# A change to a kernel

A Trainium2 kernel in raw Bass. Each change is traced through the code before it is run; then its result is given, and at the end why.

## The inputs

From the reference program:

~~~python
kernel_name = 'mk_perceiver_d1_seqx_r4_5a2f39'
~~~

The reference program's inputs, by name, type and shape:

~~~text
x: float32 [2, 256, 512]
ctx_2048: float32 [2, 4096, 512]
itok_BxS_0_1023: int32 [2, 256]
L0_xattn_W_kvc: float32 [512, 128]
L0_xattn_W_dq: float32 [512, 192]
L0_xattn_W_uq: float32 [192, 2048]
L0_xattn_W_qr: float32 [192, 1024]
L0_xattn_W_uk: float32 [128, 2048]
L0_xattn_W_kr: float32 [128, 64]
L0_xattn_W_uv: float32 [128, 2048]
L0_xattn_W_o: float32 [2048, 512]
L0_attn_Wq: float32 [512, 1024]
L0_attn_Wk: float32 [512, 512]
L0_attn_Wv: float32 [512, 512]
L0_attn_Wo: float32 [1024, 512]
L0_ffn_w_gate: float32 [1408, 512]
L0_ffn_w_up: float32 [1408, 512]
L0_ffn_w_down: float32 [512, 1408]
L0_ffn_up_reorder_index: int32 [512]
L0_ffn_down_reorder_index: int32 [1408]
~~~

## The kernel

This version passes the check below. Parts that the changes do not touch are left out, as marked.

~~~python
from contextlib import ExitStack
import numpy as np
import concourse.bass as bass
from concourse import mybir
F32 = mybir.dt.float32
BF16 = mybir.dt.bfloat16
I32 = mybir.dt.int32
U32 = mybir.dt.uint32
ALU = mybir.AluOpType
ACT = mybir.ActivationFunctionType
AX = mybir.AxisListType
P = 128
B, S, D = 2, 256, 512
LK = 4096
NT = B * S // P
TPB = S // P
DC = D // P
H, HD, KVC, QC, R = 16, 128, 128, 192, 64
QLO, QHI = P, QC - P
LOOKBACK = 8
WIN = LOOKBACK + 1
GQ = P // H
NG = P // GQ
GK = WIN * GQ
GN = 96
# ... lines 26 to 28 left out
NH, NKV, AD = 16, 8, 64
# ... lines 30 to 32 left out
VW = 66
FI = 1408
NB = FI // P
# ... lines 36 to 38 left out
NPC = NB + D // P
THALF = [(0, 6), (6, 5)]
ROUND = 1.5 * 2.0 ** 14
# ... lines 42 to 49 stand in the diff
class Banks:
    def __init__(self, tensors, done, read):
        self.tensors, self.done, self.read = tensors, done, read
        self.n, self.n_done, self.n_read = 0, [0] * len(tensors), [0] * len(tensors)
        self.slots = {}
    def take(self, key):
        assert key not in self.slots, key
        i = self.n % len(self.tensors)
        self.n += 1
        free = (self.read[i], self.n_read[i])
        self.n_done[i] += 1
        self.n_read[i] += 1
        s = Slot(self.tensors[i], free, (self.done[i], self.n_done[i]), (self.read[i], self.n_read[i]))
        self.slots[key] = s
        return s
class Own:
    def __init__(self, sem):
        self.sem, self.n = sem, 0
    def inc(self, ins):
        self.n += 1
        ins.then_inc(self.sem, 1)
# ... lines 71 to 81 left out
def turned(ti, point):
    def out(t, place):
        return [j // 3 - 1 for j in qsteps(t, place) if j and j % 3 == 0]
    if point == 0:
        return out(ti - 1, 9)[1:] + out(ti - 1, 10)[1:] if ti else []
    if point == 5:
        return (out(ti, 9) + out(ti, 10))[:1]
    return [p for place in {1: (0, 1), 2: (2, 3), 3: (4, 5), 4: (6, 7, 8)}[point] for p in out(ti, place)]
# ... lines 90 to 93 left out
class Arena:
    def __init__(self, nc, at):
        self.nc, self.at = nc, at
    def put(self, name, shape, dt=F32):
        size = int(np.prod(shape[1:])) * (2 if dt == BF16 else 4)
        t = self.nc.alloc_sbuf_tensor_at(name, shape, dt, offset=self.at)
        self.at += (size + 31) // 32 * 32
        return t
def build(nc, a, out):
    with ExitStack() as es:
        T, A, V, G, SP = nc.tensor, nc.scalar, nc.vector, nc.gpsimd, nc.sync
        def sem(name):
            return es.enter_context(nc.semaphore(name))
        banks = Banks([es.enter_context(nc.psum_tensor(f"ps{i}", [P, 512], F32)) for i in range(7)],
                      [sem(f"s_ps_done{i}") for i in range(7)], [sem(f"s_ps_read{i}") for i in range(7)])
        obank = Banks([es.enter_context(nc.psum_tensor("psO", [P, 512], F32))], [sem("s_po_done")], [sem("s_po_read")])
        at, ot_at = banks.slots, obank.slots
        m = Arena(nc, (nc.sbuf_base + 31) // 32 * 32)
        ident, identb = m.put("ident", [P, P]), m.put("identb", [P, P], BF16)
        x1, tab = m.put("x1", [P, NT * D]), m.put("tab", [P, NT * P])
        half, st, st_s = m.put("half", [P, 1]), m.put("st", [P, 12]), m.put("st_s", [P, 12])
        hN, hT = m.put("hN", [P, D]), m.put("hT", [P, D])
        segi = m.put("segi", [P, NT], I32)
        seg, beg, upos, bstart = (m.put(n, [P, NT]) for n in ("seg", "beg", "upos", "bstart"))
        idxc, idxr, di = m.put("idxc", [P, NT], I32), m.put("idxr", [P, NT], I32), m.put("di", [P, NB], I32)
        wsc = m.put("wsc", [P, 2 * NB + D // P])
        wst = [m.put(f"wst{i}", [P, 6]) for i in range(3)]
        tri = m.put("tri", [P, P])
# ... lines 122 to 160 stand in the diff
        xf, xm, xq, xqT = m.put("xf", [P, D]), m.put("xm", [P, D], BF16), m.put("xq", [P, D], BF16), m.put("xqT", [P, D], BF16)
        assert m.at <= at_fold
        m = Arena(nc, at_fold)
        wq = m.put("wq", [P, DC * NH * AD])
        assert m.at <= at_vo
        m = Arena(nc, at_vo)
        wao = m.put("wao", [P, 8 * D])
        wsg, wsu, wsd = m.put("wsg", [P, FI]), m.put("wsu", [P, FI]), m.put("wsd", [P, D])
# ... lines 169 to 185 left out
        v1 = [m.put(f"v{i}", [P, NKV * VW]) for i in range(NT)]
        g, t = [m.put(f"g{i}", [P, FW]) for i in range(2)] + [g2, g3], m.put("t", [P, FI])
# ... lines 188 to 190 left out
        qrows = nc.dram_tensor("q_rows", (NB, P, 2 * D), BF16).ap()
        qdown = nc.dram_tensor("q_down", (DC, P, FI), BF16).ap()
        scales = nc.dram_tensor("q_scales", (2 * NB + D // P, P), F32).ap()
# ... lines 194 to 200 stand in the diff
        s_var, s_rstd, s_hN = sem("s_var"), sem("s_rstd"), sem("s_hN")
# ... lines 202 to 208 stand in the diff
        s_xtop, s_xmag, s_xq = sem("s_xtop"), sem("s_xmag"), sem("s_xq")
        s_silu, s_gated = sem("s_silu"), sem("s_gated")
        s_ttop, s_tmag, s_tq, s_ot = sem("s_ttop"), sem("s_tmag"), sem("s_tq"), sem("s_ot")
        dve, act = Own(sem("s_dve_own")), Own(sem("s_act_own"))
        def take(key, ring=banks):
            ps = ring.take(key)
# ... lines 215 to 246 stand in the diff
            for k in range(DC):
                ins = T.transpose(ps.t[:, k * P:(k + 1) * P], hN[:, k * P:(k + 1) * P], ident[:])
            ins.then_inc(ps.done[0], 1)
        def pe_window_transposes(ti, s):
            for jj in range(3):
                ps = take(("wt", ti, 3 * s + jj))
                for k in range(DC):
                    o = (3 * s + jj) * D + k * P
                    ins = T.transpose(ps.t[:, k * P:(k + 1) * P], cg[:, o:o + P], ident[:])
                ins.then_inc(ps.done[0], 1)
        def pe_key_latents(ti, s):
            ps = take(("kl", ti, s))
            for jj in range(3):
                T.wait_ge(*at["wt", ti, 3 * s + jj].read)
            cb = ct[(3 * ti + s) % 2]
            matmuls([(ps.t[:, 0:3 * P], [(wkvc[:, k * KVC:(k + 1) * KVC], cb[:, k * 3 * P:(k + 1) * 3 * P])
# ... lines 263 to 268 stand in the diff
            for h in range(H):
                if turn and h == H // 2:
                    pe_turn(turned(ti + 1, 4))
                ins = T.matmul(po.t[:], ov[:, h, :], vo[:, h * D:(h + 1) * D], start=h == 0, stop=h == H - 1)
            ins.then_inc(po.done[0], 1)
            if turn:
                pe_turn(turned(ti + 1, 5))
        def pe_turn(pieces):
            for p in pieces:
                T.wait_ge(s_wout, p + 1)
                T.wait_ge(s_identb, 1)
                for n, (o, blocks) in enumerate(halves(p)):
                    ps = take(("wq", p, n))
                    pb = ps.t[:].bitcast(BF16)
                    for j in range(blocks):
                        ins = T.transpose(pb[:, j * P:(j + 1) * P], wm[p % 3][:, (o + j) * P:(o + j + 1) * P], identb[:])
                    ins.then_inc(ps.done[0], 1)
        def pe_cross(ti):
            T.wait_ge(ld["cg"], 16 * (ti + 1))
            pe_window_transposes(ti, 0)
            for s in range(3):
                if s < 2:
                    pe_window_transposes(ti, s + 1)
                else:
                    pe_h_transpose(("hT", ti), s_hN, ti)
                if ti == 0 and s == 0:
                    T.wait_ge(ld["wkvc"], 16)
# ... lines 296 to 301 stand in the diff
                for jj in range(3):
                    ins = T.transpose(ps.t[:, jj * P:(jj + 1) * P], rt[:, (3 * s + jj) * P:(3 * s + jj + 1) * P], ident[:])
                ins.then_inc(ps.done[0], 1)
# ... lines 305 to 328 stand in the diff
                ps = take(("kr", ti, s))
                T.wait_ge(*at["kl", ti, s].read)
                matmuls([(ps.t[:, 0:3 * P], [(wkr[:], kc[:, s * 3 * P:(s + 1) * 3 * P])])]).then_inc(ps.done[0], 1)
            pe_turn(turned(ti, 2))
            for n in range(4):
                ps = take(("qT", ti, n))
                T.wait_ge(s_qn, 2 * ti + n // 2 + 1)
                for i in range(4):
                    ins = T.transpose(ps.t[:, i * P:(i + 1) * P], qn[:, (4 * n + i) * P:(4 * n + i + 1) * P], ident[:])
                ins.then_inc(ps.done[0], 1)
            for n in range(4):
                ps = take(("kn", ti, n))
                for i in range(4):
                    g = 4 * n + i
                    ins = T.transpose(ps.t[0:GK, i * P:(i + 1) * P], kc[:, g * GK:(g + 1) * GK], ident[:])
                ins.then_inc(ps.done[0], 1)
            pe_turn(turned(ti, 3))
            for n in range(4):
                T.wait_ge(*at["qa", ti, n].read)
                T.wait_ge(*at["qT", ti, n].read)
            for s in range(3):
                T.wait_ge(*at["kr", ti, s].read)
# ... lines 351 to 357 stand in the diff
                          [(eg[:, g % (NG // MB) * P:(g % (NG // MB) + 1) * P], msk[:, g // (NG // MB) * GN:(g // (NG // MB) + 1) * GN]),
                           (qa[:, g * P:(g + 1) * P], kc[:, g * GK:g * GK + GN]),
                           (qr[:, g * P:(g + 1) * P], kr[:, g * GK:g * GK + GN])])
                         for i, g in enumerate(range(4 * n, 4 * n + 4))]).then_inc(ps.done[0], 1)
            if ti == NT - 1:
# ... lines 363 to 368 stand in the diff
            for n in range(4):
                if n < 3:
                    pe_weights_transposed(ti, n + 1)
                ps = take(("oc", ti, n))
# ... lines 373 to 376 left out
        def pe_weights_transposed(ti, n):
            ps = take(("pT", ti, n))
            T.wait_ge(s_prob, 4 * ti + n + 1)
            for i in range(4):
                ins = T.transpose(ps.t[0:GK, i * P:(i + 1) * P], pr[n][:, i * GK:(i + 1) * GK], ident[:])
            ins.then_inc(ps.done[0], 1)
        def pe_project_queries(i, n):
# ... lines 384 to 386 left out
            matmuls([(ps.t[:], [(hT[:, k * P:(k + 1) * P], wq[:, k * 1024 + n * 512:k * 1024 + (n + 1) * 512])
                                for k in range(DC)])]).then_inc(ps.done[0], 1)
        def pe_project_keys(i):
# ... lines 390 to 393 left out
            matmuls([(ps.t[:], [(hT[:, k * P:(k + 1) * P], wk[:, k * 512:(k + 1) * 512]) for k in range(DC)])]).then_inc(ps.done[0], 1)
        def pe_project_values(i):
# ... lines 396 to 398 left out
            matmuls([(ps.t[:], [(hT[:, k * P:(k + 1) * P], wv[:, k * 512:(k + 1) * 512]) for k in range(DC)])]).then_inc(ps.done[0], 1)
        def pe_project_transposes(i):
            for n in range(2):
                ps = take(("skT", i, n))
                T.wait_ge(s_sn, 3 * i + 1)
                for j in range(4):
                    ins = T.transpose(ps.t[:, j * P:(j + 1) * P], kn2[:, (4 * n + j) * P:(4 * n + j + 1) * P], ident[:])
                ins.then_inc(ps.done[0], 1)
            for n in range(2):
                ps = take(("sqT", i, n))
                T.wait_ge(s_sn, 3 * i + n + 2)
                for j in range(4):
                    ins = T.transpose(ps.t[:, j * P:(j + 1) * P], sn[:, (4 * n + j) * P:(4 * n + j + 1) * P], ident[:])
                ins.then_inc(ps.done[0], 1)
# ... lines 413 to 444 left out
        def pe_attention_transposes(i):
            for n in range(2):
                ps = take(("yT", i, n))
                T.wait_ge(*at["y", i, 3].read)
                for j in range(4):
                    ins = T.transpose(ps.t[:, j * P:(j + 1) * P], yn[:, (4 * n + j) * P:(4 * n + j + 1) * P], ident[:])
                ins.then_inc(ps.done[0], 1)
        def pe_attention_out(i):
# ... lines 453 to 457 left out
            matmuls([(ps.t[:], [(yT[:, k * P:(k + 1) * P], wao[:, k * D:(k + 1) * D]) for k in range(8)])]).then_inc(ps.done[0], 1)
        def pe_x_transposes(i):
# ... lines 460 to 462 left out
            for k in range(DC):
                ins = T.transpose(pb[:, k * P:(k + 1) * P], xq[:, k * P:(k + 1) * P], identb[:])
            ins.then_inc(ps.done[0], 1)
        def pe_ffn_in(i):
            for c in range(NCH):
                o, n = chunk(c)
                for key, qw in (("pg", qwg), ("pu", qwu)):
                    ps = take((key, i, c))
                    T.wait_ge(*at["xq", i].read)
                    if i == 0 and c == 0:
                        T.wait_ge(ld["qwg" if key == "pg" else "qwu"], 16)
                    wv_ = qw[:].rearrange("p (c k f) -> p c k f", c=NB, k=DC)
                    matmuls([(ps.t[:, 0:n], [(xqT[:, k * P:(k + 1) * P], wv_[:, o // P:(o + n) // P, k, :])
                                             for k in range(DC)])]).then_inc(ps.done[0], 1)
        def pe_t_transposes(i):
            for n, (o, blocks) in enumerate(THALF):
# ... lines 479 to 481 left out
                for j in range(blocks):
                    ins = T.transpose(pb[:, j * P:(j + 1) * P], tq[:, (o + j) * P:(o + j + 1) * P], identb[:])
                ins.then_inc(ps.done[0], 1)
        def pe_ffn_out(i):
            po = take(("pd", i), obank)
# ... lines 487 to 489 left out
                T.wait_ge(*at["tq", i, n].read)
            wv_ = qwd[:].rearrange("p (c k f) -> p c k f", c=DC, k=NB)
# ... lines 492 to 503 stand in the diff
            pe_project_queries(0, 0)
            pe_project_queries(0, 1)
            pe_project_values(0)
            pe_h_transpose(("shT", 1), s_hN_s, 1)
            pe_turn(turned(NT, 0))
            pe_output_projection(NT - 1, False)
# ... lines 510 to 574 left out
            pe_t_transposes(3)
            pe_ffn_out(3)
# ... lines 577 to 582 stand in the diff
                    cb = ct[(3 * ti + m // 3) % 2]
                    if 3 * ti + m // 3 >= 2:
# ... lines 585 to 587 left out
                    copy_out(cb[:].rearrange("p (k j q) -> p k j q", k=DC, j=3)[:, :, m % 3, :], ps,
                             ps.t[:].rearrange("p (k q) -> p k q", k=DC))
                if m == 4:
                    act_turned(turned(ti, 0))
# ... lines 592 to 597 stand in the diff
                    if ti:
                        A.wait_ge(*at["kr", ti - 1, s].read)
                    copy_out(rtT[:].rearrange("p (g j q) -> p j g q", g=NG, j=WIN)[:, 3 * s:3 * s + 3], ps,
# ... lines 601 to 620 stand in the diff
            act_turned(turned(ti, 3))
            act_quant(qtops(ti, 5))
            for n in range(4):
                A.wait_ge(*at["sc", ti, n].read)
                A.activation(pr[n][:], pr[n][:], ACT.Exp, scale=XSCALE).then_inc(s_exp, 1)
                if n:
                    act_quant(qtops(ti, 5 + n))
            if ti == NT - 1:
                A.wait_ge(*at["qc", NT - 1].done)
# ... lines 630 to 669 left out
        def act_unit(i, u):
            no = unit_no(i, u)
            x = px[no % 3]
            if no == 0:
                A.wait_ge(*ot_at["xo", NT - 1].done)
# ... lines 675 to 697 left out
        def act_silu(i):
            for c in range(NCH):
                n = chunk(c)[1]
                A.wait_ge(*at["pg", i, c].read)
                A.activation(g[c][:, 0:n], g[c][:, 0:n], ACT.Silu).then_inc(s_silu, 1)
        def act_t_magnitude(i):
# ... lines 704 to 706 left out
            for o, blocks in THALF:
                e = slice(o * P, (o + blocks) * P)
                A.activation(tm[:, e], t[:, e], ACT.Abs, scale=ts[i % 2][:, 4:5]).then_inc(s_tmag, 1)
        def act_t_transposed(i):
            if i:
                A.wait_ge(*ot_at["pd", i - 1].done)
            for n, (o, blocks) in enumerate(THALF):
# ... lines 714 to 725 stand in the diff
            act_project_values(0)
            act_turned(turned(NT, 0))
# ... lines 728 to 773 left out
        def copy_in(dst, ps, src):
            V.wait_ge(*ps.done)
            V.tensor_copy(dst, src).then_inc(ps.read[0], 1)
# ... lines 777 to 799 left out
        def dve_indices():
# ... lines 801 to 810 left out
            dve.inc(V.tensor_tensor(upos[:], seg[:], beg[:], ALU.subtract))
            V.wait_ge(ld["ident"], 16)
# ... lines 813 to 818 stand in the diff
                    xin = x1[:, ti * D:(ti + 1) * D]
                    if ti:
                        V.wait_ge(*at["hT", ti - 1].done)
                    else:
                        V.wait_ge(ld["x1"], 16)
                    dve_layer_norm(xin, st, hN, s_var, s_rstd, s_hN, ti)
                if s < 3:
                    for m in range(3 * s, 3 * s + 3):
                        if not on_act("wt", m):
# ... lines 828 to 831 left out
                            copy_in(ct[(3 * ti + s) % 2][:].rearrange("p (k j q) -> p k j q", k=DC, j=3)[:, :, m % 3, :], ps,
                                    ps.t[:].rearrange("p (k q) -> p k q", k=DC))
                if s:
                    ps = at["kl", ti, s - 1]
                    if ti:
                        V.wait_ge(*at["kn", ti - 1, 3].done)
                    copy_in(kc[:, 0:NG * GK].rearrange("p (g j q) -> p j g q", g=NG, j=WIN)[:, 3 * s - 3:3 * s], ps,
# ... lines 839 to 844 stand in the diff
            uc = upos[:, ti:ti + 1]
            V.tensor_scalar(mtmp[:, 0:GK], pat[:, GK:], uc, NEG, ALU.is_gt, ALU.mult)
            dve.inc(V.tensor_scalar(mtmp[:, GK:], pat[:, GK:], uc, -float(LOOKBACK), ALU.subtract, ALU.is_lt))
            V.wait_ge(dve.sem, dve.n)
            dve.inc(V.scalar_tensor_tensor(mtmp[:, GK:], mtmp[:, GK:], NEG, mtmp[:, 0:GK], ALU.mult, ALU.add))
            V.wait_ge(dve.sem, dve.n)
            if ti == 0:
                V.wait_ge(s_zero, 1)
            for b in range(MB):
                r = slice(b * P // MB, (b + 1) * P // MB)
                ins = V.tensor_tensor(msk[r, b * GN:b * GN + GK], mtmp[r, GK:], pat[r, 0:GK], ALU.add)
            ins.then_inc(s_msk, 1)
            for s in range(3):
                if not on_act("rt", s):
                    ps = at["rt", ti, s]
                    copy_in(rtT[:].rearrange("p (g j q) -> p j g q", g=NG, j=WIN)[:, 3 * s:3 * s + 3], ps,
                            ps.t[:, 0:3 * P].rearrange("p (j g q) -> p j g q", j=3, g=NG))
            if ti == 0:
                V.wait_ge(ld["tab"], 16)
            for n in range(2):
                if 2 * ti + n:
                    V.wait_ge(s_qn, 2 * ti + n)
                dve_rope(at["qr", ti, n], 8, tab[:, ti * P:ti * P + AD], tab[:, ti * P + AD:ti * P + 2 * AD], ra, rb, s_rot)
# ... lines 868 to 874 stand in the diff
                V.wait_ge(*at["rt", ti, s].read)
                V.wait_ge(*ps.done)
                rv = rtT[:, s * 3 * P:(s + 1) * 3 * P]
                V.tensor_tensor(kr[:, s * 3 * P:(s + 1) * 3 * P], ps.t[:, 0:3 * P], rv, ALU.mult).then_inc(ps.read[0], 1)
            for n in range(4):
                if not on_act("qT", n):
                    ps = at["qT", ti, n]
                    copy_in(by_hq(qr, 4 * n, 4), ps, ps.t[:].rearrange("p (h q) -> p h q", h=4))
# ... lines 883 to 885 left out
            for n in range(4):
                p, s, ps = pr[n], sm[n], at["sc", ti, n]
                sv = ps.t[:, 0:4 * GN].rearrange("p (g k) -> p g k", g=4)[:, :, 0:GK]
                pv = p[:].rearrange("p (g k) -> p g k", g=4)
# ... lines 890 to 894 left out
                V.tensor_tensor(pv, sv, s[:, 0:4].unsqueeze(2).to_broadcast([P, 4, GK]), ALU.subtract).then_inc(ps.read[0], 1)
                dve_quant(ti, 6 + n)
                V.wait_ge(s_exp, 4 * ti + n + 1)
                dve.inc(V.tensor_reduce(s[:, 4:8], pv, AX.X, ALU.add))
                V.wait_ge(dve.sem, dve.n)
                V.reciprocal(s[:, 8:12], s[:, 4:8]).then_inc(s_rec, 1)
# ... lines 901 to 946 left out
        def dve_self_norm(i):
            if i:
                V.wait_ge(*at["shT", i - 1].done)
            else:
                V.wait_ge(*at["hT", NT - 1].done)
# ... lines 952 to 1078 left out
            V.wait_ge(*po.read)
            V.tensor_tensor(ot[:], ot[:], xin, ALU.add).then_inc(s_ot, 1)
        def vector_program():
# ... lines 1082 to 1097 stand in the diff
            dve_self_rope(0, 1)
            dve_self_rope(0, 2)
            dve_self_norm(1)
            dve_output_projection(NT - 1)
# ... lines 1102 to 1168 left out
        def pool_rstd(st, var, rstd, no):
            G.wait_ge(var, no + 1)
            G.tensor_tensor(st[:, 9:10], st[:, 8:9], half[:], ALU.pow).then_inc(rstd, 1)
        def pool_gather(ti):
            if ti == 0:
                G.wait_ge(s_idx, 2)
            else:
                G.wait_ge(*at["wt", ti - 1, 8].done)
            G.indirect_dma_start(cg[:], None, a["ctx"].rearrange("b s d -> (b s) d"),
                                 bass.IndirectOffsetOnAxis(ap=idxc[:, ti:ti + 1], axis=0)).then_inc(ld["cg"], 16)
            if ti:
                G.wait_ge(*at["rt", ti - 1, 2].done)
            G.indirect_dma_start(rt[:], None, a["ktab"],
                                 bass.IndirectOffsetOnAxis(ap=idxr[:, ti:ti + 1], axis=0)).then_inc(ld["rt"], 16)
        def pool_rope(ps, dst, ra_, rb_, first, rot, made):
            av = ra_[:].rearrange("p (h d) -> p h d", h=8)
            bv = rb_[:].rearrange("p (h d) -> p h d", h=8)
            G.wait_ge(rot, 2 * first)
            G.wait_ge(*ps.read)
            G.tensor_tensor(dst.rearrange("p (h c d) -> p h c d", h=8, c=2), av.unsqueeze(2).to_broadcast([P, 8, 2, AD]),
# ... lines 1189 to 1194 stand in the diff
                pool_quant(ti, place)
            for n in range(2):
                if ti:
                    G.wait_ge(*at["qT", ti - 1, 3].done)
                pool_rope(at["qr", ti, n], qn[:, n * 1024:(n + 1) * 1024], ra, rb, 2 * ti + n + 1, s_rot, s_qn)
            pool_quant(ti, 4)
            pool_quant(ti, 5)
            for n in range(4):
                pv = pr[n][:].rearrange("p (g k) -> p g k", g=4)
                G.wait_ge(s_rec, 4 * ti + n + 1)
                G.tensor_tensor(pv, pv, sm[n][:, 8:12].unsqueeze(2).to_broadcast([P, 4, GK]), ALU.mult).then_inc(s_prob, 1)
            for place in range(6, 11):
                pool_quant(ti, place)
        def pool_rows(p):
            if p >= 3:
                G.wait_ge(s_wout, p - 2)
            else:
                G.wait_ge(ld["di"], 16)
            G.indirect_dma_start(wr[p % 3][:, 0:2 * D], None, a["w_gu"],
                                 bass.IndirectOffsetOnAxis(ap=di[:, p:p + 1], axis=0)).then_inc(ld_wr[p % 3], 16)
# ... lines 1215 to 1218 left out
        def pool_self_rope(i, n):
# ... lines 1220 to 1223 left out
            G.wait_ge(s_srot, 2 * j + 2)
            G.wait_ge(*ps.read)
            if n == 0:
                if i:
                    G.wait_ge(*at["skT", i - 1, 1].done)
                G.tensor_tensor(kn2[:].rearrange("p (h c d) -> p h c d", h=8, c=2), av.unsqueeze(2).to_broadcast([P, 8, 2, AD]),
                                bv.unsqueeze(2).to_broadcast([P, 8, 2, AD]), ALU.add).then_inc(s_sn, 1)
            else:
                if i:
                    G.wait_ge(*at["sqT", i - 1, n - 1].done)
                G.tensor_tensor(sn[:, (n - 1) * 512:n * 512], sa[j % 2][:], sbb[j % 2][:], ALU.add).then_inc(s_sn, 1)
        def pool_mask(i, u):
            no = unit_no(i, u)
            G.wait_ge(s_px, no + 1)
            if no == 0:
                G.wait_ge(ld["tri"], 16)
            if i % TPB:
                x = px[no % 3][:].rearrange("p (h k q) -> p h k q", k=2, q=P)[:, :, 1, :]
                G.tensor_tensor(x, x, tri[:].unsqueeze(1).to_broadcast([P, 4, P]), ALU.mult).then_inc(s_tri, 1)
            else:
                x = px[no % 3][:].rearrange("p (h q) -> p h q", q=P)
                G.tensor_tensor(x, x, tri[:].unsqueeze(1).to_broadcast([P, 8, P]), ALU.mult).then_inc(s_tri, 1)
# ... lines 1246 to 1264 stand in the diff
            G.wait_ge(*at["kn", NT - 1, 3].done)
            for v in v1:
                ins = G.memset(v[:].rearrange("p (x w) -> p x w", w=VW)[:, :, AD:], 1.0)
            ins.then_inc(s_v1, 1)
# ... lines 1269 to 1299 left out
        def sp_down(p):
            SP.wait_ge(s_wout, p - 2)
            r = (p - NB) * P
            SP.dma_start(wr[p % 3][:], a["w_down"][r:r + P, :]).then_inc(ld_wd[p % 3], 16)
        def sp_piece(p):
# ... lines 1305 to 1307 left out
            for n in range(len(halves(p))):
                SP.wait_ge(*at["wq", p, n].read)
            if p < NB:
# ... lines 1311 to 1341 stand in the diff
            SP.wait_ge(*at["wt", NT - 1, 8].done)
            SP.dma_start(wk[:].rearrange("p (k n) -> p k n", k=DC), a["Wk"].rearrange("(k p) n -> p k n", p=P)).then_inc(ld["wk"], 16)
            SP.wait_ge(*at["rt", NT - 1, 2].done)
            SP.dma_start(wv[:].rearrange("p (k n) -> p k n", k=DC), a["Wv"].rearrange("(k p) n -> p k n", p=P)).then_inc(ld["wv"], 16)
            sp_piece(11)
            SP.wait_ge(*at["qa", NT - 1, 3].done)
            SP.dma_start(wq[:].rearrange("p (k n) -> p k n", k=DC), a["Wq"].rearrange("(k p) n -> p k n", p=P)).then_inc(ld["wq"], 16)
# ... lines 1349 to 1355 left out
            SP.wait_ge(*at["sc", NT - 1, 3].done)
            for j, (w, name) in enumerate(((qwg, "qwg"), (qwu, "qwu"))):
                SP.dma_start(w[:].rearrange("p (c f) -> p c f", c=NB), qrows[:, :, j * D:(j + 1) * D].rearrange("c p f -> p c f")).then_inc(ld[name], 16)
            SP.dma_start(qwd[:].rearrange("p (c f) -> p c f", c=DC), qdown.rearrange("c p f -> p c f")).then_inc(ld["qwd"], 16)
            SP.wait_ge(*ot_at["xo", NT - 1].done)
# ... lines 1361 to 1365 left out
            SP.dma_start(wsd[:], scales[2 * NB:, :].rearrange("c p -> (c p)").unsqueeze(0).to_broadcast([P, D])).then_inc(ld["wsd"], 16)
# ... lines 1367 to 1369 left out
            SP.wait_ge(stored, 16 * NT)
# ... lines 1371 to 1416 left out
~~~

## The check

Each version is built for the chip and then run in the instruction-level simulator with its race detector on. The run must end, and the outputs must be finite and agree with the reference within bounds. A version can fail by a data race, a semaphore race, a deadlock, NaN or inf, wrong values, a read of memory that it has not written, or a refusal by the build. The simulator fills memory that was never written with NaN and refuses most reads of bytes that still belong to an earlier tile. The race detector takes semaphore waits and drains, with what follows from them, as order. Queue order serves between TensorE's matmuls and transposes, except in the row-tile case below; on another engine it does not order a compute instruction's write after an earlier compute instruction's read, whatever the distance. It also counts as data races, when nothing orders them, two engines on one PSUM bank and 32-partition quadrant, reads included; two matmuls from different row tiles of one tiling mode into one bank and quadrant; and two Pool instructions in which different Q7 cores both read or both write the same 16 partitions, the cores being counted from each operand's start partition. A wait on an engine's compute instruction covers its earlier compute instructions. Most reads of SBUF or PSUM bytes last written under another tensor's name are refused, padding included.

## Change 1, to the kernel above

~~~diff
--- before.py
+++ after.py
@@ -42,8 +42,11 @@
 FP8_MAX = 448.0
 EPS = 1e-5
 HG = 4
+NP = H // 2
+NHG = H // HG
+PW = 3 * P
 SMALL = 19264
-QSTEPS = [[1, 1, 1, 1, 1, 1, 0, 0, 0, 0, 0]] + [[1, 1, 1, 0, 1, 1, 1, 1, 1, 0, 5]] * 2 + [[1, 1, 1, 0, 1, 1, 1, 1, 1, 0, 6]]
+QSTEPS = [[0, 0, 0, 0, 1, 1, 1, 1, 1, 1, 0]] + [[1, 1, 1, 0, 1, 1, 1, 1, 1, 0, 5]] * 2 + [[1, 1, 1, 0, 1, 1, 1, 1, 1, 0, 6]]
 class Slot:
     def __init__(self, t, free, done, read):
         self.t, self.free, self.done, self.read = t, free, done, read
@@ -122,39 +125,51 @@
         at_rows = m.at
         cg, rt = m.put("cg", [P, WIN * D]), m.put("rt", [P, WIN * 2 * R])
         at_quant = m.at
-        wr = [m.put(f"wr{i}", [P, FI]) for i in range(3)]
+        wr = [m.put("wr0", [P, FI])]
+        at_wr1 = m.at
+        wr.append(m.put("wr1", [P, FI]))
+        at_wr2 = m.at
+        wr.append(m.put("wr2", [P, FI]))
         wm = [m.put(f"wm{i}", [P, FI], BF16) for i in range(2)]
         at_fold = m.at
-        g_lo, g_hi = m.put("g_lo", [P, H * KVC]), m.put("g_hi", [P, H * KVC])
+        gq, uq_hi = m.put("gq", [P, NP * PW]), m.put("uq_hi", [P, NP * P])
         at_vo = m.at
         vo = m.put("vo", [P, H * D])
         at_small = m.at
-        wqr_lo, wqr_hi = m.put("wqr_lo", [P, H * R]), m.put("wqr_hi", [P, H * R])
-        wdq, wkvc, wkr = m.put("wdq", [P, DC * QC]), m.put("wkvc", [P, DC * KVC]), m.put("wkr", [P, 2 * R])
+        wqr_lo, wqr_hi = m.put("wqr_lo", [P, H * R]), m.put("wqr_hi", [P, H * R // 2])
+        wdq, wkvc, wkr = m.put("wdq", [P, DC * 2 * P]), m.put("wkvc", [P, DC * KVC]), m.put("wkr", [P, 2 * R])
         pat, mtmp = m.put("pat", [P, 2 * GK]), m.put("mtmp", [P, 2 * GK])
         msk = m.put("msk", [P, MB * GN], BF16)
         wm.append(m.put("wm2", [P, FI], BF16))
         m.at = at_small + SMALL
         at_tiles = m.at
         kn = m.put("kn", [P, NG * KVC])
+        at_pt = m.at
         pt = [m.put(f"pt{i}", [P, 4 * P]) for i in range(2)]
         pr = [m.put(f"pr{i}", [P, 4 * GK]) for i in range(4)]
         sm = [m.put(f"sm{i}", [P, 12]) for i in range(4)]
+        at_oc = m.at
         oc = m.put("oc", [P, P * H])
         at_scores = m.at
         qc = m.put("qc", [P, 2 * P])
         ct = [m.put(f"ct{i}", [P, DC * 3 * P]) for i in range(2)]
-        kc, kr = m.put("kc", [P, NG * GK + GN - GK]), m.put("kr", [P, NG * GK + GN - GK])
+        kc = m.put("kc", [P, NG * GK + GN - GK])
+        at_kr = m.at
+        kr = m.put("kr", [P, NG * GK + GN - GK])
         rtT = m.put("rtT", [P, WIN * P])
+        at_qa = m.at
         qa, qr, qn = (m.put(n, [P, P * H]) for n in ("qa", "qr", "qn"))
         ra, rb = m.put("ra", [P, 512]), m.put("rb", [P, 512])
         eg = m.put("eg", [P, NG // MB * P], BF16)
         assert m.at <= nc.sbuf_usable_end
-        m = Arena(nc, at_tiles)
-        wset = [dict(uq_lo=m.put(f"uq_lo{s}", [P, HG * HD]), uq_hi=m.put(f"uq_hi{s}", [QHI, HG * HD]),
-                     uk=m.put(f"uk{s}", [KVC, HG * HD]), uv=m.put(f"uv{s}", [KVC, HG * HD]),
-                     wo=m.put(f"wo{s}", [HD, HG * D])) for s in range(2)]
-        tw = [m.put(f"tw{i}", [P, 2 * P + QC]) for i in range(2)]
+        uq_lo = Arena(nc, at_tiles).put("uq_lo", [P, H * HD])
+        uk, uv = Arena(nc, at_pt).put("uk", [KVC, H * HD]), Arena(nc, at_oc).put("uv", [KVC, H * HD])
+        m = Arena(nc, at_qa)
+        wo = [m.put(f"wo{g}", [HD, HG * D]) for g in range(NHG - 1)] + [Arena(nc, at_kr).put("wo3", [HD, HG * D])]
+        m = Arena(nc, at_wr2)
+        tw = [m.put(f"tw{i}", [P, PW + 2 * P]) for i in range(2)]
+        m = Arena(nc, at_wr1)
+        uvT = [m.put(f"uvT{i}", [P, HG * HD]) for i in range(2)]
         m = Arena(nc, at_rows)
         wk, wv = m.put("wk", [P, DC * NKV * AD]), m.put("wv", [P, DC * NKV * AD])
         qwu, qwd = m.put("qwu", [P, DC * FI], BF16), m.put("qwd", [P, NB * D], BF16)
@@ -194,7 +209,7 @@
         ld = {n: sem("s_ld_" + n) for n in (
             "ident", "segi", "bstart", "pat", "wdq", "x1", "tab", "wkvc", "wkr", "wqr", "wq", "wk", "wv", "wao", "tri", "cg", "rt", "di",
             "qwg", "qwu", "qwd", "wsg", "wsu", "wsd")}
-        ld_w = [{n: sem(f"s_ld_{n}{s}") for n in ("uq_lo", "uq_hi", "uk", "uv", "wo")} for s in range(2)]
+        ld_w = [{n: sem(f"s_ld_{n}{g}") for n in ("uq_lo", "uq_hi", "uk", "uv", "wo")} for g in range(NHG)]
         ld_wr, ld_wd = [sem(f"s_ld_wr{i}") for i in range(3)], [sem(f"s_ld_wd{i}") for i in range(3)]
         put_wb, put_sc = [sem(f"s_put_wb{i}") for i in range(3)], sem("s_put_sc")
         stored = sem("s_stored")
@@ -202,7 +217,7 @@
         s_var_s, s_rstd_s, s_hN_s = sem("s_var_s"), sem("s_rstd_s"), sem("s_hN_s")
         s_var_f, s_rstd_f, s_xscale = sem("s_var_f"), sem("s_rstd_f"), sem("s_xscale")
         s_idx, s_eg, s_zero, s_msk, s_qn = sem("s_idx"), sem("s_eg"), sem("s_zero"), sem("s_msk"), sem("s_qn")
-        s_rot, s_exp, s_rec, s_prob, s_qcz = sem("s_rot"), sem("s_exp"), sem("s_rec"), sem("s_prob"), sem("s_qcz")
+        s_rot, s_exp, s_rec, s_prob = sem("s_rot"), sem("s_exp"), sem("s_rec"), sem("s_prob")
         s_identb, s_v1, s_srot, s_sn = sem("s_identb"), sem("s_v1"), sem("s_srot"), sem("s_sn")
         s_px, s_tri = sem("s_px"), sem("s_tri")
         s_wtop, s_wmag, s_wadd, s_wout, s_wsc = (sem(n) for n in ("s_wtop", "s_wmag", "s_wadd", "s_wout", "s_wsc"))
@@ -215,32 +230,57 @@
             if ps.free[1]:
                 T.wait_ge(*ps.free)
             return ps
-        def by_hq(buf, h0, n):
-            return buf[:].rearrange("p (q h) -> p h q", h=H)[:, h0:h0 + n, :]
+        def by_hq(buf, h0, n, step=1):
+            return buf[:].rearrange("p (q h) -> p h q", h=H)[:, h0:h0 + (n - 1) * step + 1:step, :]
+        def gq_lo(h):
+            return gq[:, h // 2 * PW + h % 2 * P:h // 2 * PW + (h % 2 + 1) * P]
+        def gq_hi(h):
+            return gq[h % 2 * QHI:(h % 2 + 1) * QHI, h // 2 * PW + 2 * P:(h // 2 + 1) * PW]
         def matmuls(parts):
             for o, terms in parts:
                 for n, (l, rh) in enumerate(terms):
                     ins = T.matmul(o, l, rh, start=n == 0, stop=n == len(terms) - 1)
             return ins
-        def pe_head_transposes(h):
-            s, e, r = h // HG % 2, h % HG * HD, h // HG // 2 + 1
-            ps = take(("tr", h))
-            for k, o, n in (("uq_lo", 0, P), ("uq_hi", P, QHI), ("uk", QC, P), ("uv", QC + P, P)):
-                if h % HG == 0:
-                    T.wait_ge(ld_w[s][k], 16 * r)
-                ins = T.transpose(ps.t[:, o:o + n], wset[s][k][:, e:e + HD], ident[0:n, 0:n])
+        def pe_query_transposes(j):
+            g = 2 * j // HG
+            ps = take(("uq", j))
+            for i, k in enumerate(("uq_lo", "uq_lo", "uq_hi")):
+                if 2 * j % HG == 0 and i != 1:
+                    T.wait_ge(ld_w[g][k], 16 if k == "uq_lo" else 32)
+                src = uq_lo[:, (2 * j + i) * HD:(2 * j + i + 1) * HD] if i < 2 else uq_hi[:, j * P:(j + 1) * P]
+                ins = T.transpose(ps.t[:, i * P:(i + 1) * P], src, ident[:])
             ins.then_inc(ps.done[0], 1)
-        def pe_head_fold(h):
-            s, e, r = h // HG % 2, h % HG * D, h // HG // 2 + 1
-            t = tw[h % 2]
-            pg = take(("g", h))
-            T.wait_ge(*at["tr", h].read)
-            matmuls([(pg.t[:, 0:P], [(t[:, 0:P], t[:, QC:QC + P])]),
-                     (pg.t[0:QHI, P:2 * P], [(t[:, P:QC], t[:, QC:QC + P])])]).then_inc(pg.done[0], 1)
-            pv = take(("vo", h))
-            if h % HG == 0:
-                T.wait_ge(ld_w[s]["wo"], 16 * r)
-            matmuls([(pv.t[:], [(t[:, QC + P:QC + 2 * P], wset[s]["wo"][:, e:e + D])])]).then_inc(pv.done[0], 1)
+            ps = take(("uk", j))
+            if 2 * j % HG == 0:
+                T.wait_ge(ld_w[g]["uk"], 16)
+            for i in range(2):
+                ins = T.transpose(ps.t[:, i * P:(i + 1) * P], uk[:, (2 * j + i) * HD:(2 * j + i + 1) * HD], ident[:])
+            ins.then_inc(ps.done[0], 1)
+        def pe_query_fold(j):
+            t = tw[j % 2]
+            ps = take(("g", j))
+            T.wait_ge(*at["uq", j].read)
+            T.wait_ge(*at["uk", j].read)
+            for i in range(2):
+                T.matmul(ps.t[:, i * P:(i + 1) * P], t[:, i * P:(i + 1) * P], t[:, PW + i * P:PW + (i + 1) * P], start=True, stop=True)
+            for i in range(2):
+                ins = T.matmul(ps.t[i * QHI:(i + 1) * QHI, 2 * P:PW], t[:, 2 * P + i * QHI:2 * P + (i + 1) * QHI],
+                               t[:, PW + i * P:PW + (i + 1) * P], start=True, stop=True, tile_position=(0, i * QHI))
+            ins.then_inc(ps.done[0], 1)
+        def pe_value_transposes(g):
+            ps = take(("uv", g))
+            T.wait_ge(ld_w[g]["uv"], 16)
+            for i in range(HG):
+                h = g * HG + i
+                ins = T.transpose(ps.t[:, i * P:(i + 1) * P], uv[:, h * HD:(h + 1) * HD], ident[:])
+            ins.then_inc(ps.done[0], 1)
+        def pe_output_fold(g):
+            T.wait_ge(*at["uv", g].read)
+            T.wait_ge(ld_w[g]["wo"], 16)
+            for i in range(HG):
+                ps = take(("vo", g * HG + i))
+                T.matmul(ps.t[:], uvT[g % 2][:, i * HD:(i + 1) * HD], wo[g][:, i * D:(i + 1) * D],
+                         start=True, stop=True).then_inc(ps.done[0], 1)
         def pe_h_transpose(key, made, no):
             ps = take(key)
             T.wait_ge(made, no + 1)
@@ -263,6 +303,9 @@
                                          for k in range(DC)])]).then_inc(ps.done[0], 1)
         def pe_output_projection(ti, turn):
             po = take(("xo", ti), obank)
+            if ti == 0:
+                T.wait_ge(*at["vo", H - 2].read)
+                T.wait_ge(*at["vo", H - 1].read)
             for n in range(4):
                 T.wait_ge(*at["oc", ti, n].read)
             ov = oc[:].rearrange("p (q h) -> p h q", h=H)
@@ -296,6 +339,10 @@
                 pe_key_latents(ti, s)
                 if s == 0:
                     pe_turn(turned(ti, 0))
+            if ti == 0:
+                for g in range(1, NHG):
+                    pe_value_transposes(g)
+                    pe_output_fold(g)
             T.wait_ge(ld["rt"], 16 * (ti + 1))
             for s in range(3):
                 ps = take(("rt", ti, s))
@@ -305,24 +352,33 @@
             pq = take(("qc", ti))
             T.wait_ge(*at["hT", ti].read)
             if ti == 0:
-                T.wait_ge(ld["wdq"], 16)
-            matmuls([(pq.t[:, 0:P], [(wdq[:, k * QC:k * QC + QLO], hT[:, k * P:(k + 1) * P]) for k in range(DC)]),
-                     (pq.t[0:QHI, P:2 * P], [(wdq[:, k * QC + QLO:(k + 1) * QC], hT[:, k * P:(k + 1) * P])
-                                             for k in range(DC)])]).then_inc(pq.done[0], 1)
+                T.wait_ge(ld["wdq"], 32)
+            matmuls([(pq.t[:, n * P:(n + 1) * P], [(wdq[:, (2 * k + n) * P:(2 * k + n + 1) * P], hT[:, k * P:(k + 1) * P])
+                                                   for k in range(DC)]) for n in range(2)]).then_inc(pq.done[0], 1)
             pe_turn(turned(ti, 1))
             if ti == 0:
-                T.wait_ge(ld["wqr"], 32)
-                T.wait_ge(s_qcz, 1)
+                T.wait_ge(ld["wqr"], 48)
+            ps = [take(("qr", ti, n)) for n in range(2)]
+            T.wait_ge(*pq.read)
             for n in range(2):
-                ps = take(("qr", ti, n))
-                T.wait_ge(*pq.read)
-                matmuls([(ps.t[:], [(qc[:, 0:P], wqr_lo[:, n * 512:(n + 1) * 512]),
-                                    (qc[:, P:2 * P], wqr_hi[:, n * 512:(n + 1) * 512])])]).then_inc(ps.done[0], 1)
-            for n in range(4):
-                ps = take(("qa", ti, n))
-                matmuls([(ps.t[:, i * P:(i + 1) * P],
-                          [(g_lo[:, h * P:(h + 1) * P], qc[:, 0:P]), (g_hi[:, h * P:(h + 1) * P], qc[:, P:2 * P])])
-                         for i, h in enumerate(range(4 * n, 4 * n + 4))]).then_inc(ps.done[0], 1)
+                T.matmul(ps[n].t[:], qc[:, 0:P], wqr_lo[:, n * 512:(n + 1) * 512], start=True, stop=False)
+            for n in range(2):
+                r = slice(n * QHI, (n + 1) * QHI)
+                T.matmul(ps[n].t[:], qc[r, P:2 * P], wqr_hi[r, :], start=False, stop=True,
+                         tile_position=(n * QHI, 0)).then_inc(ps[n].done[0], 1)
+            if ti == 0:
+                T.wait_ge(*at["g", NP - 1].read)
+            for m in range(2):
+                ps = [take(("qa", ti, 2 * m + n)) for n in range(2)]
+                for n in range(2):
+                    for i in range(4):
+                        T.matmul(ps[n].t[:, i * P:(i + 1) * P], gq_lo(8 * m + 2 * i + n), qc[:, 0:P], start=True, stop=False)
+                for i in range(4):
+                    for n in range(2):
+                        ins = T.matmul(ps[n].t[:, i * P:(i + 1) * P], gq_hi(8 * m + 2 * i + n), qc[n * QHI:(n + 1) * QHI, P:2 * P],
+                                       start=False, stop=True, tile_position=(n * QHI, 0))
+                        if i == 3:
+                            ins.then_inc(ps[n].done[0], 1)
             if ti == 0:
                 T.wait_ge(ld["wkr"], 48)
             for s in range(3):
@@ -351,7 +407,7 @@
             T.wait_ge(s_msk, ti + 1)
             if ti == 0:
                 T.wait_ge(s_eg, 1)
-                T.wait_ge(s_zero, 1)
+                T.wait_ge(s_zero, 2)
             for n in range(4):
                 ps = take(("sc", ti, n))
                 matmuls([(ps.t[:, i * GN:(i + 1) * GN],
@@ -363,6 +419,8 @@
                 pe_h_transpose(("shT", 0), s_hN_s, 0)
             if ti:
                 pe_output_projection(ti - 1, True)
+            else:
+                pe_turn(turned(0, 4) + turned(0, 5))
             for n in range(4):
                 T.wait_ge(*at["kn", ti, n].read)
             pe_weights_transposed(ti, 0)
@@ -492,12 +550,13 @@
             matmuls([(po.t[:], [(tqT[:, k * P:(k + 1) * P], wv_[:, :, k, :]) for k in range(NB)])]).then_inc(po.done[0], 1)
         def tensor_program():
             T.wait_ge(ld["ident"], 16)
-            pe_head_transposes(0)
-            for h in range(H):
-                if h + 1 < H:
-                    pe_head_transposes(h + 1)
-                pe_head_fold(h)
-            T.wait_ge(*at["vo", H - 1].read)
+            pe_query_transposes(0)
+            for j in range(NP):
+                if j + 1 < NP:
+                    pe_query_transposes(j + 1)
+                pe_query_fold(j)
+            pe_value_transposes(0)
+            pe_output_fold(0)
             for ti in range(NT):
                 pe_cross(ti)
             pe_project_keys(0)
@@ -577,6 +636,17 @@
         def copy_out(dst, ps, src):
             A.wait_ge(*ps.done)
             A.activation(dst, src, ACT.Copy).then_inc(ps.read[0], 1)
+        def act_query_fold(j):
+            if j >= 2:
+                A.wait_ge(*at["g", j - 2].done)
+            copy_out(tw[j % 2][:, 0:PW], at["uq", j], at["uq", j].t[:, 0:PW])
+            copy_out(tw[j % 2][:, PW:], at["uk", j], at["uk", j].t[:, 0:2 * P])
+        def act_output_fold(g):
+            if g >= 2:
+                A.wait_ge(*at["vo", (g - 1) * HG - 1].done)
+            copy_out(uvT[g % 2][:], at["uv", g], at["uv", g].t[:])
+            for h in range(g * HG, (g + 1) * HG, 2):
+                copy_out(vo[:, h * D:(h + 1) * D], at["vo", h], at["vo", h].t[:])
         def act_cross(ti):
             for m in range(9):
                 if on_act("wt", m):
@@ -592,6 +662,9 @@
                 if m % 3 == 2 and m > 2:
                     act_quant(qtops(ti, m // 3 - 1))
             copy_out(hT[:], at["hT", ti], at["hT", ti].t[:])
+            if ti == 0:
+                for g in range(1, NHG):
+                    act_output_fold(g)
             for s in range(3):
                 if on_act("rt", s):
                     ps = at["rt", ti, s]
@@ -601,20 +674,19 @@
                              ps.t[:, 0:3 * P].rearrange("p (j g q) -> p j g q", j=3, g=NG))
             pq = at["qc", ti]
             A.wait_ge(*pq.done)
-            A.activation(qc[:, 0:P], pq.t[:, 0:P], ACT.Copy)
-            A.activation(qc[0:QHI, P:2 * P], pq.t[0:QHI, P:2 * P], ACT.Copy).then_inc(pq.read[0], 1)
+            A.activation(qc[:], pq.t[:, 0:2 * P], ACT.Copy).then_inc(pq.read[0], 1)
             act_turned(turned(ti, 1))
             act_quant(qtops(ti, 2) + qtops(ti, 3))
             for n in (0, 2):
                 ps = at["qa", ti, n]
-                copy_out(by_hq(qa, 4 * n, 4), ps, ps.t[:].rearrange("p (h q) -> p h q", h=4))
+                copy_out(by_hq(qa, 8 * (n // 2) + n % 2, 4, 2), ps, ps.t[:].rearrange("p (h q) -> p h q", h=4))
             act_quant(qtops(ti, 4))
             act_turned(turned(ti, 2))
             for n in (0, 2):
                 ps = at["qT", ti, n]
                 copy_out(by_hq(qr, 4 * n, 4), ps, ps.t[:].rearrange("p (h q) -> p h q", h=4))
             if ti == 0:
-                A.wait_ge(s_zero, 1)
+                A.wait_ge(s_zero, 2)
             for n in (0, 2):
                 ps = at["kn", ti, n]
                 copy_out(kn[0:GK, n * 512:(n + 1) * 512], ps, ps.t[0:GK, :])
@@ -714,12 +786,11 @@
                 ps = at["tq", i, n]
                 copy_out(tqT[:, o * P:(o + blocks) * P], ps, ps.t[:].bitcast(BF16)[:, 0:blocks * P])
         def scalar_program():
-            for h in range(H):
-                ps = at["tr", h]
-                if h >= 2:
-                    A.wait_ge(*at["vo", h - 2].done)
-                copy_out(tw[h % 2][:], ps, ps.t[:, 0:2 * P + QC])
-            A.wait_ge(*at["vo", H - 1].read)
+            for g in range(NHG):
+                A.dma_start(uk[:, g * HG * HD:(g + 1) * HG * HD], a["W_uk"][:, g * HG * HD:(g + 1) * HG * HD]).then_inc(ld_w[g]["uk"], 16)
+            for j in range(NP):
+                act_query_fold(j)
+            act_output_fold(0)
             for ti in range(NT):
                 act_cross(ti)
             A.wait_ge(*at["kn", NT - 1, 3].done)
@@ -813,6 +884,9 @@
             dve.inc(V.tensor_reduce(mtmp[:, 0:P // MB], ident[:].rearrange("p (b q) -> p q b", b=MB), AX.X, ALU.add))
             V.wait_ge(dve.sem, dve.n)
             V.tensor_copy(eg[:].rearrange("p (q h) -> p q h", h=H), mtmp[:, 0:P // MB].unsqueeze(2).to_broadcast([P, P // MB, H])).then_inc(s_eg, 1)
+        def dve_output_fold(g):
+            for h in range(g * HG + 1, (g + 1) * HG, 2):
+                copy_in(vo[:, h * D:(h + 1) * D], at["vo", h], at["vo", h].t[:])
         def dve_cross(ti):
             for s in range(4):
                 if s == 1:
@@ -839,6 +913,8 @@
                             ps.t[:, 0:3 * P].rearrange("p (j g q) -> p j g q", j=3, g=NG))
                 dve_quant(ti, s)
             if ti == 0:
+                for g in range(1, NHG):
+                    dve_output_fold(g)
                 V.wait_ge(ld["pat"], 16)
             else:
                 V.wait_ge(*at["sc", ti - 1, 3].done)
@@ -868,7 +944,7 @@
             for n in range(4):
                 if not on_act("qa", n):
                     ps = at["qa", ti, n]
-                    copy_in(by_hq(qa, 4 * n, 4), ps, ps.t[:].rearrange("p (h q) -> p h q", h=4))
+                    copy_in(by_hq(qa, 8 * (n // 2) + n % 2, 4, 2), ps, ps.t[:].rearrange("p (h q) -> p h q", h=4))
                     dve_quant(ti, 4 + n // 2)
             for s in range(3):
                 ps = at["kr", ti, s]
@@ -1082,16 +1158,10 @@
             dve_indices()
             V.wait_ge(ld["ident"], 16)
             V.tensor_copy(identb[:], ident[:]).then_inc(s_identb, 1)
-            V.wait_ge(s_zero, 1)
-            for h in range(H):
-                ps = at["g", h]
-                V.wait_ge(*ps.done)
-                V.tensor_copy(g_lo[:, h * P:(h + 1) * P], ps.t[:, 0:P])
-                V.tensor_copy(g_hi[0:QHI, h * P:(h + 1) * P], ps.t[0:QHI, P:2 * P]).then_inc(ps.read[0], 1)
-                ps = at["vo", h]
-                copy_in(vo[:, h * D:(h + 1) * D], ps, ps.t[:])
-            V.wait_ge(*at["vo", H - 1].read)
-            V.memset(qc[QHI:, P:], 0.0).then_inc(s_qcz, 1)
+            for j in range(NP):
+                ps = at["g", j]
+                copy_in(gq[:, j * PW:(j + 1) * PW], ps, ps.t[:, 0:PW])
+            dve_output_fold(0)
             for ti in range(NT):
                 dve_cross(ti)
             dve_self_rope(0, 0)
@@ -1189,6 +1259,11 @@
                             bv.unsqueeze(2).to_broadcast([P, 8, 2, AD]), ALU.add).then_inc(made, 1)
         def pool_cross(ti):
             pool_rstd(st, s_var, s_rstd, ti)
+            if ti == 0:
+                G.wait_ge(*at["vo", H - 1].done)
+                G.memset(kr[:, NG * GK:], 0.0).then_inc(s_zero, 1)
+                pool_rows(1)
+                pool_rows(2)
             if ti + 1 < NT:
                 pool_gather(ti + 1)
             for place in range(4):
@@ -1246,19 +1321,13 @@
         def gpsimd_program():
             G.memset(half[:], -0.5)
             pool_gather(0)
-            G.memset(g_hi[:], 0.0)
-            G.memset(wqr_hi[:], 0.0)
             G.memset(msk[:], 0.0).then_inc(s_zero, 1)
-            G.wait_ge(*at["vo", H - 1].read)
+            G.memset(kc[:, NG * GK:], 0.0)
+            G.wait_ge(*at["g", NP - 1].done)
             G.memset(kn[:], 0.0)
             for t in pt:
                 G.memset(t[:], 0.0)
-            for t in (kc, kr):
-                ins = G.memset(t[:, NG * GK:], 0.0)
-            ins.then_inc(s_zero, 1)
             pool_rows(0)
-            pool_rows(1)
-            pool_rows(2)
             for ti in range(NT):
                 pool_cross(ti)
             pool_rstd(st_s, s_var_s, s_rstd_s, 0)
@@ -1311,31 +1380,39 @@
                 SP.dma_start(qrows[p], wm[p % 3][:, 0:2 * D]).then_inc(put_wb[p % 3], 16)
             else:
                 SP.dma_start(qdown[p - NB], wm[p % 3][:]).then_inc(put_wb[p % 3], 16)
+        def sp_heads(g):
+            c = slice(g * HG * HD, (g + 1) * HG * HD)
+            SP.dma_start(uv[:, c], a["W_uv"][:, c]).then_inc(ld_w[g]["uv"], 16)
+            SP.dma_start(wo[g][:].rearrange("p (h d) -> p h d", h=HG), a["W_o"][c, :].rearrange("(h p) d -> p h d", p=HD)).then_inc(ld_w[g]["wo"], 16)
         def sync_program():
             SP.dma_start(ident[:], a["eye"]).then_inc(ld["ident"], 16)
             SP.dma_start(segi[:], a["itok"].rearrange("b (t p) -> p (b t)", p=P)).then_inc(ld["segi"], 16)
             SP.dma_start(bstart[:], a["bstart"]).then_inc(ld["bstart"], 16)
+            for g in range(NHG):
+                c = slice(g * HG * HD, (g + 1) * HG * HD)
+                SP.dma_start(uq_lo[:, c], a["W_uq"][0:QLO, c]).then_inc(ld_w[g]["uq_lo"], 16)
+                hi = a["W_uq"][QLO:QC, c].rearrange("r (j i n) -> r i j n", i=2, n=HD)
+                for i in range(2):
+                    SP.dma_start(uq_hi[i * QHI:(i + 1) * QHI, g * HG * HD // 2:(g + 1) * HG * HD // 2].rearrange("r (j n) -> r j n", n=HD),
+                                 hi[:, i]).then_inc(ld_w[g]["uq_hi"], 16)
+            sp_heads(0)
+            SP.dma_start(wkvc[:].rearrange("p (k n) -> p k n", k=DC), a["W_kvc"].rearrange("(k p) n -> p k n", p=P)).then_inc(ld["wkvc"], 16)
+            SP.dma_start(x1[:].rearrange("p (t d) -> p t d", t=NT), a["x"].rearrange("b (t p) d -> p (b t) d", p=P)).then_inc(ld["x1"], 16)
+            sp_heads(1)
             SP.dma_start(di[:], a["d_idx"].rearrange("(c p) -> p c", p=P)).then_inc(ld["di"], 16)
-            for g in range(H // HG):
-                s, col = g % 2, g * HG * HD
-                for k, src in (("uq_lo", a["W_uq"][0:QLO, col:col + HG * HD]), ("uq_hi", a["W_uq"][QLO:QC, col:col + HG * HD]),
-                               ("uk", a["W_uk"][:, col:col + HG * HD]), ("uv", a["W_uv"][:, col:col + HG * HD]),
-                               ("wo", a["W_o"][col:col + HG * HD, :].rearrange("(h p) d -> p h d", p=HD))):
-                    if g >= 2:
-                        SP.wait_ge(*at["vo" if k == "wo" else "tr", HG * (g - 2) + HG - 1].done)
-                    w = wset[s][k]
-                    SP.dma_start(w[:].rearrange("p (h d) -> p h d", h=HG) if k == "wo" else w[:], src).then_inc(ld_w[s][k], 16)
             SP.dma_start(pat[:], a["pat"]).then_inc(ld["pat"], 16)
-            SP.dma_start(wdq[:].rearrange("p (k n) -> p k n", k=DC), a["W_dq"].rearrange("(k p) n -> p k n", p=P)).then_inc(ld["wdq"], 16)
-            SP.dma_start(x1[:].rearrange("p (t d) -> p t d", t=NT), a["x"].rearrange("b (t p) d -> p (b t) d", p=P)).then_inc(ld["x1"], 16)
+            sp_heads(2)
+            wd = wdq[:].rearrange("p (k n) -> p k n", k=DC)
+            SP.dma_start(wd[:, :, 0:QC], a["W_dq"].rearrange("(k p) n -> p k n", p=P)).then_inc(ld["wdq"], 16)
+            SP.dma_start(wd[:, :, QC:], a["W_dq"][:, QLO:QC].rearrange("(k p) n -> p k n", p=P)).then_inc(ld["wdq"], 16)
+            sp_heads(3)
+            SP.dma_start(wqr_lo[:], a["W_qr"][0:QLO, :]).then_inc(ld["wqr"], 16)
+            for n in range(2):
+                SP.dma_start(wqr_hi[n * QHI:(n + 1) * QHI, :], a["W_qr"][QLO:QC, n * 512:(n + 1) * 512]).then_inc(ld["wqr"], 16)
             SP.dma_start(tab[:].rearrange("p (t d) -> p t d", t=NT), a["qtab"].rearrange("(t p) d -> p t d", p=P)).then_inc(ld["tab"], 16)
-            SP.dma_start(wkvc[:].rearrange("p (k n) -> p k n", k=DC), a["W_kvc"].rearrange("(k p) n -> p k n", p=P)).then_inc(ld["wkvc"], 16)
             SP.dma_start(wkr[:, 0:R], a["W_kr"]).then_inc(ld["wkr"], 16)
             SP.dma_start(wkr[:, R:R + R // 2], a["W_kr"][:, R // 2:R]).then_inc(ld["wkr"], 16)
             SP.dma_start(wkr[:, R + R // 2:2 * R], a["W_kr"][:, 0:R // 2]).then_inc(ld["wkr"], 16)
-            SP.dma_start(wqr_lo[:], a["W_qr"][0:QLO, :]).then_inc(ld["wqr"], 16)
-            SP.wait_ge(s_zero, 1)
-            SP.dma_start(wqr_hi[0:QHI, :], a["W_qr"][QLO:QC, :]).then_inc(ld["wqr"], 16)
             SP.dma_start(tri[:], a["tri"]).then_inc(ld["tri"], 16)
             for p in range(11):
                 sp_piece(p)
~~~

### Trace

1. Hunks, in order.
- Constants NP=8, NHG=4, PW=384; `QSTEPS[0]` moves its six steps to places 4 to 9.
- Arena: `gq`, `uq_hi` replace `g_lo`, `g_hi`; `wqr_hi` halves, `wdq` widens; `uq_lo`, `uk`, `uv`, `wo`, `tw`, `uvT` overlay tile buffers and `wr1`, `wr2`.
- Semaphores: `ld_w` per group of four heads; `s_qcz` removed.
- TensorE: fold by head pairs and by groups of four; `qr` and `qa` use 64-row tiles.
- ScalarE, VectorE: new fold copies; `qc` copied whole; `qa` evacuated with head step 2.
- GpSimd: memsets moved, `s_zero` reaches 2 in `pool_cross(0)`, `pool_rows(1)` and `(2)` later.
- SP and ACT queues: loads reordered, waits on reused weight slots gone.

2. Do the overlays fit? `gq` has 3072 columns and `uq_hi` 1024, equal to the old 2048+2048, so `at_vo` is unchanged. `uq_lo` is 8192 B over `kn` (8192 B). `uk` is 8192 B over `pt` and `pr` (4096+4608 B). `uv` equals `oc`. Three `wo` tiles are 24576 B, exactly `qa`, `qr`, `qn`. `wo3` takes 8192 B of `kr` plus `rtT` (4704+4608 B). `tw` takes 5120 B of `wr2`'s 5632; `uvT` takes 4096 B of `wr1`. The small block loses 2048 B and gains 1024. All fit.

3. Are the overlaid bytes reused too soon? `kn` and `pt` are cleared after `G.wait_ge(*at["g", NP - 1].done)`, and g 7 follows every `uq_lo` and `uk` transpose on TensorE. The `kr` tail memset and `pool_rows(1)`, `(2)` wait for `at["vo", H - 1].done`, which follows the last reads of `wo3`, `uvT` and `tw`. `rtT`, `qa`, `qr`, `qn` and `oc` are written only after PSUM results that TensorE issues after vo 15. Those waits cover the earlier reads.

4. Do the zeros arrive? `s_zero` is 1 at `msk` and 2 at the `kr` tail; the `kc` tail, `kn` and `pt` memsets precede the second increment. TensorE waits `s_zero` 2 before the scores, and ScalarE before its `kn` copy. VectorE's odd `kn` copies stand partly in left-out lines, but `pool_rstd` of tile 0 follows the `kn` memset and VectorE's hN depends on that rstd. Closed.

5. Can the pool wait for vo 15 lock up? `pool_rstd(…, 0)` comes first, so hN, hT and the key latents proceed; vo 4 to 15 follow on TensorE after kl 2. ScalarE copies hT and then runs `act_output_fold(1..3)`; VectorE finishes its kl copies and then runs `dve_output_fold`. The tile-0 quantiser has no steps at places 0 to 3, so none of them needs rows 1 or 2. No cycle is printed. With steps at places 4 to 9, j=3 falls at place 7, so piece 0 is in `turned(0, 4)`, which the new `else` issues; the matching ScalarE call is in left-out lines.

6. Fold slots. `tw[j % 2]` at j=2 waits g 0, at j=7 g 5. `uvT[0]` at g=2 waits `at["vo", 3].done`, its last reader; at g=3, vo 7. vo 0 to 3 are split even to ScalarE, odd to VectorE. `pe_output_projection(0)` waits vo 14 and vo 15 read, which covers both engines. Closed.

7. Are the loads complete? `uq_hi` has two DMAs and a wait of 32; `wdq` two and 32; `wqr` three and 48. `wdq` block k holds columns 0:192, then 128:192 again, so the second `qc` block holds the high part on partitions 0–63 and 64–127. That matches `gq_hi` and `wqr_hi[r, :]`, and every byte of `qc` is written by the single copy, which explains the removal of `s_qcz`.

8. The pair fold: two full matmuls into columns 0:256, then outputs at partitions 0–63 and 64–127 of columns 256:384. Each has `start=True, stop=True` and nothing accumulates, so cleared bits cost nothing. The two high ones are column tiles on different quadrants, so they do not conflict.

9. `qr`: for n=0 the bank gets one `start=True` matmul over all 512 columns, then one `start=False` from rows 0–63; n=1 uses another bank and rows 64–127. One group per bank, bits set over all 512 columns, so the second adds. The two row tiles go to different banks, so no row-tile conflict arises.

10. `qa`: does the same reasoning hold with four column groups in one bank? For m=0, n=0 the first loop issues
`T.matmul(ps[n].t[:, i * P:(i + 1) * P], gq_lo(8 * m + 2 * i + n), qc[:, 0:P], start=True, stop=False)`
for i=0,1,2,3. The Trainium skill's PSUM page states that a first matmul clears the written bits over the whole 2 KiB bank in the quadrants it writes, then sets only its own columns; data stays.
- i=0: bits set on 0:128.
- i=1: all cleared, set on 128:256.
- i=2: set on 256:384 only.
- i=3: set on 384:512 only.

11. Then the second loop issues `gq_hi(...)` with `start=False`. At i=0 columns 0:128 have clear bits, so the product overwrites the low part. The same happens at i=1 and i=2. Only i=3 adds. With n=1 the other bank behaves alike, and m=1 repeats it. The removed code issued each head's low and high terms back to back, closing one group before the next start.

12. Effect: heads 8m+2i+n with i below 3 are 0–5 and 8–13, twelve of sixteen. Each keeps only the 64 high components of its query latent and loses the 128 low ones. `qa` feeds the scores through `(qa[:, g * P:(g + 1) * P], kc[...])`, then softmax and the output, on all four tiles. Values stay finite: every byte is written. No printed line restores the low part.

13. The evacuation `by_hq(qa, 8 * (n // 2) + n % 2, 4, 2)` maps bank n=2m+n' to heads 8m+n', +2, +4, +6, agreeing with TensorE. The stop index is start+7, in range. So indexing is not the fault.

14. Weighing: the cleared accumulation groups in `qa` occur on every schedule. No certain race, deadlock or unwritten read was found in the printed lines. The forecast is a run to the end with finite outputs that miss the reference bounds.

Verdict before the run: it gives wrong values (chance of passing: 4 in 100).

### Result

The version failed with a data race.

~~~text
RaceCondition: Single-core race (core 0)
READ(half_53) without proper synchronization with prior op WRITE(half_53) which is Pool instruction #5, but this READ is only synchronized with Pool instructions through #4.
Prior Instruction I-4713 :  PL Memset out=[dt.float32@half_53_set:[[1, 128], [1, 1]]] mode=Const constant=3204448256 
Current Instruction I-4732 :  PL TensorTensor wait:S[s_var]>=1 out=[dt.float32@st_54_set+9:[[12, 128], [1, 1]]] in=[dt.float32@st_54_set+8:[[12, 128], [1, 1]], dt.float32@half_53_set:[[1, 128], [1, 1]]] op=AluOpType.pow  update:S[s_rstd]++1
~~~

## Trying a fix

Pool's TensorTensor in `pool_rstd` reads `half`, written by Pool's Memset, instruction #5; its wait `s_var` ≥ 1 brings order only through #4. Queue position is not completion. Before the change, VectorE waited `s_zero` 1, incremented after `half`, and Pool waited vo 15's read, which VectorE made later. The change removed VectorE's early wait and Pool's read wait; the replacement, g 7 done, has no printed path back to that memset. Pool needs a wait on a later Pool increment before `pool_cross`. Waiting `s_zero` 1 directly after the `msk` memset serves every later reader of `half` and orders increment 2 after 1.

Separately, steps 10 to 12 hold: later starts clear open `qa` groups. Each low product must be followed by its high product before the bank's next start.

~~~diff
--- before.py
+++ after.py
@@ -371,8 +371,7 @@
             for m in range(2):
                 ps = [take(("qa", ti, 2 * m + n)) for n in range(2)]
-                for n in range(2):
-                    for i in range(4):
+                for i in range(4):
+                    for n in range(2):
                         T.matmul(ps[n].t[:, i * P:(i + 1) * P], gq_lo(8 * m + 2 * i + n), qc[:, 0:P], start=True, stop=False)
-                for i in range(4):
                     for n in range(2):
                         ins = T.matmul(ps[n].t[:, i * P:(i + 1) * P], gq_hi(8 * m + 2 * i + n), qc[n * QHI:(n + 1) * QHI, P:2 * P],
@@ -1323,4 +1322,5 @@
             pool_gather(0)
             G.memset(msk[:], 0.0).then_inc(s_zero, 1)
+            G.wait_ge(s_zero, 1)
             G.memset(kc[:, NG * GK:], 0.0)
             G.wait_ge(*at["g", NP - 1].done)
~~~

The `s_zero` wait covers the `half` memset and depends only on Pool's own earlier work, so it cannot lock up. In `qa`, each bank now has one open group at a time; a later start clears bits of finished columns but leaves their data. Each bank keeps one row tile for its high terms, and its done increment stays last. Remaining risks are a left-out ScalarE turn for piece 0 and another order formerly supplied by the removed waits. Chance of passing: 73 in 100.

The patched version passed the check.

The run confirms that the race is gone and the outputs agree; the patched version was not run on a chip. The wait cures the reported fault, but makes the `kc` memset wait for `msk`. The `qa` hunk, not run alone, gives up issuing all low products before the high ones. By the rule that step 10 cites, one start per bank would also serve. "Pool needs a wait" is too strong: the removed `V.wait_ge(s_zero, 1)`, put back on VectorE before the layer norm of tile 0, would also order `half` before `pool_rstd`, which waits for `s_var`. The latter was not run.

## Why change 1 failed

A wait on a compute instruction covers its engine's earlier compute instructions, and queue order alone does not count on Pool: that is the checker's rule. Before the change, the detour through VectorE covered the unsignalled `half`. On the chip, the Trainium skill's GPSIMD page puts the hazard where a different core wrote the partitions; here both operands start at partition 0, so each core reads its own bytes. Likely only the checker objects.

The trace in hindsight. Step 14's forecast of a run to the end, and with it the verdict of wrong values, was false: the run stopped at the data race. That step found no certain race because no step traced `half`. Step 1 listed GpSimd's memsets as moved and `s_qcz` as removed, yet not the removed `V.wait_ge(s_zero, 1)`. Step 4 followed only the zeroed buffers on `s_zero`, and step 5 used `pool_rstd` as a starting point without asking what orders its operand. Listing what the deleted pair of waits carried, namely each Pool memset up to `msk`, then seeking another path to `pool_rstd`, would have shown it.

Steps 10 to 12 hold by the rule that step 10 cites, but the race stopped the check before `qa` was computed, so no run showed that fault. The patched version lacks it: each low product gets its high product before the next start in its bank.

To carry over. When a change removes a cross-engine wait or swaps a wait's target, list every earlier instruction the old chain covered, unsignalled memsets on the same Pool queue included, and find what still orders each later conflicting access to the same bytes, on every engine.
